# A change to a kernel

A Trainium2 kernel in raw Bass. Each change is traced through the code before it is run; then its result is given, and at the end why.

## The inputs

The reference program's inputs, by name, type and shape:

~~~text
L0_attn_x: float32 [2, 1024, 512]
L0_attn_Wq: float32 [512, 512]
L0_attn_bq: float32 [512]
L0_attn_Wk: float32 [128, 512]
L0_attn_bk: float32 [128]
L0_attn_Wv: float32 [128, 512]
L0_attn_bv: float32 [128]
L0_attn_Wo: float32 [512, 512]
L0_attn_bo: float32 [512]
L0_ffn_gate_w: float32 [1408, 512]
L0_ffn_up_w: float32 [1408, 512]
L0_ffn_down_w: float32 [512, 1408]
L0_ffn_gate_s: float32 [1408]
L0_ffn_up_s: float32 [1408]
L0_ffn_down_s: float32 [512]
~~~

## The kernel

This version passes the check below. Parts that the changes do not touch are left out, as marked.

~~~python
import itertools
from contextlib import ExitStack
import numpy as np
import concourse.bass as bass
import concourse.mybir as mybir
F32 = mybir.dt.float32
F32R = mybir.dt.float32r
BF16 = mybir.dt.bfloat16
ALU = mybir.AluOpType
ACT = mybir.ActivationFunctionType
AX = mybir.AxisListType
B, T, D = 2, 1024, 512
NKV, HD, F = 8, 16, 1408
KT = D // 128
FI = F // 128
# ... lines 16 to 21 left out
NC_ = 16 * len(KPART)
class Count:
    def __init__(self, sem):
        self.sem, self.v, self.after = sem, 0, {}
    def next(self, key=None, n=1):
        self.v += n
        self.after[key] = self.v
        return self.sem, n
    def at(self, key=None):
        return self.sem, self.after.get(key, 1)
# ... lines 32 to 34 left out
    def wait_ge(self, sem, value):
        if value > self.passed.get(sem, 0):
            self.passed[sem] = value
            self.e.wait_ge(sem, value)
# ... lines 39 to 47 left out
def post_ln_layer(nc, xT_d, x_d, wqk_d, wv_d, bqk_d, bv_d, wo_d, bo_d, wf_d, gs_d, us_d, ds_d,
# ... lines 49 to 54 left out
    with ExitStack() as ctx:
# ... lines 56 to 62 left out
        ds = sb("ds", [128, 512])
# ... lines 64 to 69 left out
        st = sb("st", [128, 4, 6])
        mv = sb("mv", [128, 4, 2])
        ve = sb("ve", [128, 2, 4])
# ... lines 73 to 81 left out
        A = sb("A", [128, 17152])
# ... lines 83 to 93 left out
        wf = A[:, 0:16896].rearrange("p (i j c) -> p i j c", i=FI, j=3)
# ... lines 95 to 97 left out
        def at(name, off, shape, dt=F32):
            return nc.alloc_sbuf_tensor_at(name, shape, dt, offset=base + off)
# ... lines 100 to 107 left out
        wh = [at(f"wh{m}", p, [128, KT, 128], F32R)
              for m, p in enumerate((84608, in_a(2048), in_a(0), in_a(512), 82560))]
# ... lines 110 to 131 left out
        AT = [Bn[:, o + 1024 * i:o + 1024 * i + 1024] for i in range(6)]
# ... lines 133 to 138 left out
        PV = ctx.enter_context(nc.psum_tensor("PV", [128, 512], F32))
        sg = [at("sg0", 8192, [128, 512])[:, :], at("sg1", 28672, [128, 512])[:, :]]
        hTx = [[at(f"hT{p}{i}", 2048 * (2 * i + j), [128, 512], F32R) for j, p in enumerate("hl")] for i in range(2)]
        x1Tx = [[at(f"x1T{p}{n}", o + 8192 * j, [128, KT, 512], F32R) for j, p in enumerate("hl")]
                for n, o in enumerate((12288, 32 * ((base_a + 8223) // 32) - base))]
        hTz = [[at(f"hz{p}{i}", (12288 + 4096 * i if i < 4 else in_a(12800 + 1024 * (i - 4))) + 2048 * j, [128, 512], F32R)
                for j, p in enumerate("hl")] for i in range(KEPT)]
# ... lines 146 to 148 left out
        wr = [[at(f"wr{i}_{j}", wplace[3 * i + j], [128, 512], F32R) for j in range(3)] for i in range(FI)]
        ath1 = [at(f"ath1{k}", in_a(12800 + 1024 * k), [128, 1024], F32R) for k in range(KT)]
        atl1 = [at(f"atl1{k}", 66176 + 4096 * ((4 + k) % 6), [128, 1024], F32R) for k in range(KT)]
        woh1 = [at(f"woh1{k}", p, [128, 512], F32R)
                for k, p in enumerate((in_a(6160), in_a(6672), 90752, 92800))]
        yt = [at(f"yt{j}", 12288 + 4096 * j, [128, 1024])[:, :] for j in range(2)]
        x1Tf = [at("x1Tf0", 10240, [128, KT, 512]), at("x1Tf1", 36864, [128, KT, 512])]
        hTf = [at(f"hTf{i}", 30720 + 2048 * i, [128, 512])[:, :] for i in range(3)]
        zzf = at("zzf", 30720 + 14336, [128, 4, 512])
        lowsum, lowf = at("lowsum", 80512, [128, 512])[:, :], at("lowf", 78464, [128, 512])[:, :]
        x1 = [x1a[:, :, :], x1b[:, :, :]]
        def zz(x, t):
            return A[:, 512 * t:512 * t + 512] if x else zzf[:, t, :]
        def pair_of(tile, j):
            return tile[:, 2 * j:2 * j + 2, :].rearrange("p j c -> p (j c)")
        def bank(i):
            return PS2[:, i, :] if i < 3 else PV[:, :]
        def cols_of(i, h):
            return [t[:, 512 * h:512 * h + 512] for t in (qraw[i], qrots[i], cosT, sinT)]
        def h_parts(q):
            return hTx[q % 2] if q < 4 * FI - KEPT else hTz[q - 4 * FI + KEPT]
# ... lines 170 to 175 left out
        landed = counts_of("l_", (
            [f"xT{h}{k}" for h in range(2) for k in range(KT)] + [f"wq{m}" for m in range(5)]
            + ["bqk", "swap", "sel", "sin0", "cos0", "sin1", "cos1", "wv", "bv", "id", "wo", "bo", "ds", "gs", "us"]
            + [f"x{b}{part}" for b in range(B) for part in range(4)] + ["xTb0", "xTb1"]
            + [f"wf{i}" for i in range(FI)] + ["wo2", "wo3"]))
# ... lines 181 to 190 left out
        out_out = counts_of("out_out", range(2))
# ... lines 192 to 195 left out
        pe_flag, pe_turn, pe_gate, pe_down = count("pe_flag"), count("pe_turn"), count("pe_gate"), count("pe_down")
# ... lines 197 to 202 left out
        dve_y, dve_st, dve_x1, dve_flag = count("dve_y"), count("dve_st"), count("dve_x1"), count("dve_flag")
        dve_gate, dve_h, dve_x, dve_z = count("dve_gate"), count("dve_h"), count("dve_x"), count("dve_z")
# ... lines 205 to 208 left out
        pool_low, pool_ve, pool_add = count("pool_low"), count("pool_ve"), count("pool_add")
# ... lines 210 to 245 left out
        def pieces(c):
            return [slice(0, 128), slice(128, 512)] if c % 8 == 7 and c < 4 * SPLIT else [slice(0, 512)]
        score_bank = {}
        for c in range(4 * SPLIT):
            for p in range(len(pieces(c))):
                score_bank[c, p] = len(score_bank) % 3
        oldest = len(score_bank)
        last_ring = [oldest % 3, (oldest + 1) % 3, (oldest + 2) % 3, 4, 5]
        for i, (u, g) in enumerate(itertools.product(range(SPLIT, U), crosswise)):
            score_bank[4 * u + g, 0] = last_ring[i % 5]
        def score_tile(i):
            return PS2[:, i, :] if i < 3 else PSA[:, i - 4, :]
        def piece(c, p):
            return c if p == len(pieces(c)) - 1 else (c, p)
        def free_banks(u):
            last = score_bank[4 * u + 2, 0]
            return (last + 1) % 3, last
        def ffn_slots(x):
            if x:
                order = [("turn", 0), ("turn", 1), 0, 1, *range(3, FI + 6), ("out", 0), ("out", 1), FI + 6,
                         ("out", 2), ("out", 3), *range(FI + 7, 4 * FI)]
            else:
                order = [("turn", 0), ("turn", 1)]
                for q in range(4 * FI):
                    tb, i = divmod(q, FI)
                    order += [q, *([("out", 2 * q - 6), ("out", 2 * q - 5)] if q in (3, 4) else ())]
                    order += [("turn", 2 * tb + 2 + (i == 6))] if i in (4, 6) and tb < 3 else []
            slots = {what: (513 + j) % 2 for j, what in enumerate(order)}
            if x:
                slots["turn", 1] = slots["turn", 0]
            return slots
        def stays(x):
            return HELD if x else 4 * FI - 2
        def gate_pairs(x, tb, i, j, k):
            if x:
                return [(wr[i][j][:, 128 * k:128 * k + 128], t[:, k, :]) for t in x1Tx[tb % 2]]
            return [(wf[:, i, j, 128 * k:128 * k + 128], x1Tf[tb % 2][:, k, :])]
        def gate_bank(x, q, j):
            if x and q == 2:
                return PS2[:, score_bank[4 * U - 3 + j, 0], :]
# ... lines 286 to 291 stand in the diff
            w = Once(e)
            bank_free, slot_free = [None] * 6, [None] * 2
            first_half_free = [None] * 2
            def clear(point):
                if point:
                    w.wait_ge(*point)
            def product(ps, b, m, h, k, first, last, done=None):
                if b == 0 and m in (0, 4):
                    w.wait_ge(*landed[f"wq{m}"].at())
                    w.wait_ge(*landed[f"xT{h}{k}"].at())
                    pairs = [(wqk[:, m, k, :], xT[:, h, k, :])]
                elif b == 0:
                    w.wait_ge(*pool_split.at(("x0", h, k)))
                    w.wait_ge(*pool_split.at(("w0", m)))
                    pairs = [(v[m][:, k, :], t[4 * h + k][:, :]) for v, t in ((wh0, xh0), (wl0, xh0), (wh0, xl0))]
                else:
                    w.wait_ge(*pool_split.at(("x", h)))
                    w.wait_ge(*pool_split.at(("w", m)))
                    hi, lo = xh[4 * h + k][:, :], xl[:, h, k, :]
                    pairs = [(wh[m][:, k, :], hi), (wl[m][:, k, :], hi), (wh[m][:, k, :], lo)]
                for i, (v, t) in enumerate(pairs):
                    end = i == len(pairs) - 1
                    op = e.matmul(ps, v, t, start=first and i == 0, stop=last and end)
                    if end and done:
                        op.then_inc(*done)
            def fill(i, h, *ks):
                for k in ks:
                    done = pe_first.next((i, h)) if k == KT - 1 else None
                    product(PSA[:, 2 * i + h, :], 0, (4, 0)[i], h, k, k == 0, k == KT - 1, done)
            def swap_pairs(i, h, ps):
                w.wait_ge(*act_ev.at(("first", i, h)))
                w.wait_ge(*landed["swap"].at())
                e.matmul(ps, swap, cols_of(i, h)[0], start=True, stop=True).then_inc(*pe_swap.next((i, h)))
            def pick(i, h, m0, ps, point):
                w.wait_ge(*point)
                w.wait_ge(*act_pick.at("sel"))
                c = slice(512 * h, 512 * h + 512)
                e.matmul(ps, sel[:, m0, :], hi_r[i][:, c], start=True, stop=False)
                e.matmul(ps, sel[:, m0 + 1, :], lo_r[i][:, c], start=False, stop=True).then_inc(
                    *pe_pick.next((i, h, m0)))
            def project_half(j, h, i, ks):
                b, m = jobs[j]
                clear(bank_free[i])
                for k in ks:
                    done = pe_proj.next((b, m, h)) if k == KT - 1 else None
                    product(bank(i), b, m, h, k, k == 0, k == KT - 1, done)
                if ks[-1] == KT - 1:
                    bank_free[i] = act_ev.at((b, m, h))
            def value_rows(b, t, i):
# ... lines 341 to 348 left out
                c = slice(128 * (t % 4), 128 * (t % 4) + 128)
                for k in range(KT):
                    op = e.matmul(bank(i)[:, c], xT[:, h, k, c], wv[:, k, :], start=(k == 0), stop=(k == KT - 1))
# ... lines 352 to 376 left out
            def scores(u, g, p=0):
# ... lines 378 to 388 left out
                rows = slice(64 * (g // 2), 64 * (g // 2) + NC_ + 2)
                e.matmul(score_tile(i)[:, cols], Kt[n % 3][rows, 128 * kt:128 * kt + 128],
                         Qt[n % 3][rows, g % 2, 512 * qh + cols.start:512 * qh + cols.stop], start=True, stop=True).then_inc(
# ... lines 392 to 410 left out
            def out_project(x, b, t2, banks, frees):
                for j in range(2):
                    t = 2 * t2 + j
                    ps = banks[j]
                    clear(frees[j])
                    c = slice(128 * t, 128 * t + 128)
                    for k in range(KT):
                        if b == 0:
                            w.wait_ge(*pool_split.at(("at", k)))
                            w.wait_ge(*pool_split.at(("wo", k)))
                            pairs = [(ath[k][:, c], woh[:, k, :]), (atl[k][:, c], woh[:, k, :]),
                                     (ath[k][:, c], wol[:, k, :])]
                        elif x:
                            w.wait_ge(*dve_parts.at(("rows", k)))
                            w.wait_ge(*dve_parts.at(("out", k)))
                            pairs = [(ath1[k][:, c], woh1[k][:, :]), (atl1[k][:, c], woh1[k][:, :]),
                                     (ath1[k][:, c], wol[:, k, :])]
                        else:
                            w.wait_ge(*landed["wo2"].at())
                            w.wait_ge(*pool_at.at(4 + k))
                            pairs = [(AT[(4 + k) % 6][:, c], wo[:, k, :])]
                        for i, (t_, v) in enumerate(pairs):
                            op = e.matmul(ps, t_, v, start=(k == 0 and i == 0),
                                          stop=(k == KT - 1 and i == len(pairs) - 1))
# ... lines 435 to 440 left out
                e.matmul(slot_pair(s)[0:1, 0, 0:1], lowb[:, :], ones[:, :], start=True, stop=True).then_inc(*pe_flag.next())
                slot_free[s], first_half_free[s] = dve_flag.at("flag"), None
            def turn_rows(x, tb, pair):
                s = ffn_slots(x)["turn", 2 * tb + pair]
                ps = slot_pair(s)
                b, t2 = tb // 2, 2 * (tb % 2) + pair
                clear(slot_free[s])
                w.wait_ge(*dve_x1.at((x and b == 1, b, t2)))
                w.wait_ge(*landed["id"].at())
                for j in range(2):
                    for k in range(KT):
                        op = e.transpose(ps[:, j, 128 * k:128 * k + 128], x1[b][:, 2 * t2 + j, 128 * k:128 * k + 128],
                                         ident[:, :])
                op.then_inc(*pe_turn.next((x, tb, pair)))
                slot_free[s] = (dve_x if x else act_x).at(("turn", tb, pair))
            def gate_products(x, q, first, last):
                tb, i = divmod(q, FI)
                if first == 0 and not (x and q == 2):
                    clear(slot_free[ffn_slots(x)[q]])
                if first == 0:
                    if x and tb:
                        w.wait_ge(*dve_x.at(("x", tb, 1)))
                        w.wait_ge(*dve_x.at(("x", tb, 3)))
                    else:
                        for pair in range(2):
                            w.wait_ge(*(dve_x if x else act_x).at(("turn", tb, pair)))
                    if x:
                        w.wait_ge(*wr_in[i, 0].at())
                steps = [(j, k, m) for j in range(2) for k in range(KT) for m in range(2 if x else 1)]
                for j, k, m in steps[first:last]:
                    if x and q == 2 and (k, m) == (0, 0):
                        w.wait_ge(*act_exp.at(4 * U - 3 + j))
                    v, t = gate_pairs(x, tb, i, j, k)[m]
                    op = e.matmul(gate_bank(x, q, j), v, t, start=(k == 0 and m == 0),
                                  stop=(k == KT - 1 and m == (1 if x else 0)))
                if last >= len(steps):
# ... lines 477 to 493 stand in the diff
                tb, i = divmod(q, FI)
                if q == 0:
                    w.wait_ge(*act_exp.at(4 * U - 1))
                    w.wait_ge(*act_pv.at(2 * NG - 1))
                    if x:
                        w.wait_ge(*dve_gate.at((x, 2)))
                for t in range(4):
                    if i == 0 and tb > 0:
                        w.wait_ge(*dve_z.at((x, "scale", tb - 1, t)))
                    down_tile(x, q, t, pe_down.next((x, q)) if t == 3 else None)
            def feed_forward(x):
                series = fill_series() if x else {}
                done = 0
                bank_free[4], bank_free[5] = first_half_free[0], slot_free[0]
                for u in range(SPLIT, U):
                    for g in crosswise:
                        scores(u, g)
                    if x and u in (SPLIT, SPLIT + 2):
                        turn_rows(x, 0, (u - SPLIT) // 2)
                    for _ in range(series.get(u, 0)):
                        gate_products(x, 0, done, done + 1)
                        done += 1
                    weigh(u - 1)
                slot_free[0], first_half_free[0] = bank_free[5], None
                if x:
                    gate_products(x, 1, 0, 4)
                weigh(U - 1)
                if x:
                    gate_products(x, 1, 4, 16)
                    gate_products(x, 2, 0, 16)
                    gate_products(x, 3, 0, 16)
                    down(x, 0)
                else:
                    for pair in range(2):
                        turn_rows(x, 0, pair)
                for q in range(2 if x else 0, 4 * FI):
                    tb, i = divmod(q, FI)
                    if not x or q >= 4:
                        gate_products(x, q, 0, 16 if x else 8)
                    first_out = FI + 5 if x else 3
                    if q in (first_out, first_out + 1):
                        for t2 in (2 * (q - first_out), 2 * (q - first_out) + 1):
                            s = ffn_slots(x)["out", t2]
                            out_project(x, 1, t2, [PSA[:, 2 * s + j, :] for j in range(2)], [slot_free[s], None])
                            slot_free[s] = dve_y.at((x, 1, 2 * t2 + 1))
                    if not x and i in (4, 6) and tb < 3:
                        turn_rows(x, tb + 1, (4, 6).index(i))
                    if 1 <= q <= stays(x):
# ... lines 542 to 549 stand in the diff
            fill(1, 0, 0, 1)
            swap_pairs(0, 0, bank(0))
            fill(1, 0, 2, 3)
            fill(0, 1, 0, 1)
            swap_pairs(1, 0, bank(2))
            fill(0, 1, 2, 3)
            pick(0, 0, 0, PSA[:, 0, :], dve_lo.at((0, 0)))
            fill(1, 1, 0)
            swap_pairs(0, 1, bank(1))
            for a in range(2):
                pick(1, 0, 2 + 2 * a, bank(2 * a), dve_lo.at((1, 0)))
            fill(1, 1, 1, 2, 3)
            pick(0, 1, 0, PSA[:, 1, :], dve_lo.at((0, 1)))
            bank_free[0:3] = [act_pick.at(("q", 0, 0)), dve_rope.at((0, 1)), dve_pick.at(("q", 0, 1))]
            first_rows = [[act_pick.at(("k", 1)), dve_pick.at(("k", 1)), act_pick.at(("q", 0, 0)), dve_pick.at(("q", 0, 1))],
                          [act_pick.at(("q", 1, 0)), act_pick.at(("q", 1, 1))]]
            w.wait_ge(*act_pick.at(("k", 1)))
            w.wait_ge(*dve_pick.at(("k", 1)))
            w.wait_ge(*act_ev.at(("first", 1, 1)))
            halves = itertools.count()
            def advance(times):
                for _ in range(times):
                    maxima_half(next(halves))
            advance(4)
            swap_pairs(1, 1, bank(3))
            value_rows(0, 0, 0)
            for k in range(7):
                advance(4)
                if k == 4:
                    for a, i in ((0, 2), (1, 3)):
                        pick(1, 1, 2 + 2 * a, bank(i), pool_cs.at("lo"))
                        bank_free[i] = act_pick.at(("q", 1, a))
                if k < 4:
                    value_rows(0, 2 * k + 1, (2 * k + 1) // 4)
                    if 2 * k + 2 < 8:
                        value_rows(0, 2 * k + 2, (2 * k + 2) // 4)
# ... lines 586 to 597 left out
            def background(u):
                at_u, pair = divmod(u, 16), free_banks(u)
                if at_u in project_at:
                    for h, i in enumerate(pair):
# ... lines 602 to 605 left out
                if at_u in out_at:
                    t2 = out_at[at_u]
                    out_project(False, 0, t2, [bank(i) for i in pair], [bank_free[i] for i in pair])
                    for j, i in enumerate(pair):
# ... lines 610 to 634 left out
        def scalar(e):
# ... lines 636 to 658 left out
            def evacuate_raw(j, h, i):
# ... lines 660 to 667 left out
                e.activation(qraw[j % 2][:, 512 * h:512 * h + 512], bank(i), ACT.Identity, bias=bqk[:, m:m + 1]).then_inc(
                    *act_ev.next((b, m, h)))
            def round_half(j, h):
                c = slice(512 * h, 512 * h + 512)
                w.wait_ge(*pool_rope.at((j, "rope")))
                e.copy(qrots[j % 2][:, c].bitcast(F32R), qraw[j % 2][:, c]).then_inc(*act_hi.next((j, h)))
            def exponent(u, g):
                c = 4 * u + g
                for p, cols in enumerate(pieces(c)):
# ... lines 677 to 679 left out
                    e.activation(Pb[c % NP_][:, cols], score_tile(score_bank[c, p])[:, cols], ACT.Exp, scale=0.25).then_inc(
# ... lines 681 to 704 left out
            def gate(x, q):
# ... lines 706 to 709 left out
                if q >= 2:
                    w.wait_ge(*(dve_h if x else dve_gate).at((x, q - 2)))
                e.activation(sg[q % 2], gate_bank(x, q, 0), ACT.Silu, scale=gs[:, i:i + 1]).then_inc(
                    *act_silu.next((x, q)))
            def round_h(q):
# ... lines 715 to 720 left out
                elif q >= 2:
                    w.wait_ge(*pe_down.at((True, q - 2)))
                w.wait_ge(*dve_gate.at((True, q)))
                e.copy(h_parts(q)[0][:, :], sg[q % 2]).then_inc(*act_h.next(q))
# ... lines 725 to 729 left out
            def round_rows(k):
# ... lines 731 to 734 left out
                e.copy(ath1[k][:, :], AT[(4 + k) % 6]).then_inc(*act_parts.next(("rows", k)))
# ... lines 736 to 788 left out
            place(Qt[0][:, 0, 0:512], bank(0), pe_pick.at((1, 0, 2)), ("q", 0, 0))
# ... lines 790 to 799 left out
            for a, i in ((0, 2), (1, 3)):
                place(Qt[0][:, a, 512:1024], bank(i), pe_pick.at((1, 1, 2 + 2 * a)), ("q", 1, a))
# ... lines 802 to 804 left out
            for u in range(SPLIT):
                at_u = divmod(u, 16)
                for g in range(4):
                    exponent(u, g)
                    if g == 2 and at_u in project_at:
                        for h, i in enumerate(free_banks(u)):
# ... lines 811 to 826 left out
        def vector(e):
            w = Once(e)
            before_ln = []
            def turn_pairs(i, h, ps, rc):
# ... lines 831 to 833 left out
                e.tensor_tensor(qrot, ps, sin, ALU.mult).then_inc(*dve_rope.next(("swap", i, h)))
                w.wait_ge(*dve_rope.at(("swap", i, h)))
                w.wait_ge(*pool_cs.at((i, h)))
                e.tensor_tensor(raw, rc, qrot, ALU.add).then_inc(*dve_rope.next((i, h)))
            def low_first(i, h):
                c = slice(512 * h, 512 * h + 512)
# ... lines 840 to 845 left out
            def add_values(b, h, i):
# ... lines 847 to 849 left out
                e.tensor_tensor(
                    Vp[:, b, 4 * h:4 * h + 4, :, 0:HD], bank(i).rearrange("p (t v c) -> p t v c", t=4, v=NKV),
                    bv[:, :].rearrange("p (o v c) -> p o v c", o=1, v=NKV).to_broadcast([128, 4, NKV, HD]),
                    ALU.add).then_inc(*dve_val.next((b, h)))
# ... lines 854 to 878 left out
            def join_max(hh):
                top, rest = nmx[:, hh % 2, 0:16], nmx[:, hh % 2, 16:24]
                for k in (16 * hh + 14, 16 * hh + 15):
                    w.wait_ge(*dve_max[slot_of(k)].at(k))
                e.tensor_tensor(top[:, 0:8], top[:, 0:8], rest, ALU.min).then_inc(*dve_ms.next(("join", hh)))
# ... lines 884 to 902 left out
            def measure_rows(src, points, key):
                for point in points + before_ln:
                    w.wait_ge(*point)
                for j, row in enumerate(src):
                    e.bn_stats(st[:, j, :], row).then_inc(*dve_st.next(("stats", key)))
                w.wait_ge(*dve_st.at(("stats", key)))
                for j in range(len(src)):
                    e.bn_aggr(mv[:, j, :], st[:, j, :]).then_inc(*dve_st.next(("aggr", key)))
            def scale_rows(rows, key, done, done_key):
                w.wait_ge(*pool_ve.at(("pow", key)))
                for j, row in enumerate(rows):
                    e.tensor_scalar(row, row, mv[:, j, 0:1], ve[:, 1, j:j + 1], ALU.subtract, ALU.mult).then_inc(
                        *done.next(done_key))
                before_ln[:] = [done.at(done_key)]
            def rows_of(b, t2):
                return [x1[b][:, 2 * t2 + j, :] for j in range(2)]
# ... lines 919 to 922 left out
            def add_rows(x, b, t2, banks):
                for j, row in enumerate(rows_of(b, t2)):
                    w.wait_ge(*pe_out.at((x, b, 2 * t2 + j)))
                    w.wait_ge(*pool_xb.at((b, 7)))
                    e.tensor_tensor(row, row, banks[j], ALU.add).then_inc(*dve_y.next((x, b, 2 * t2 + j)))
# ... lines 928 to 938 left out
            def turn_blocks(b, t2, y, *points):
# ... lines 940 to 942 left out
                for j in range(2):
                    e.transpose(y[:, 512 * j:512 * j + 512], x1[b][:, 2 * t2 + j, :]).then_inc(
                        *dve_turn.next((2 * b + t2 // 2, t2 % 2)))
            def gate(x, q):
# ... lines 947 to 949 left out
                out = sg[q % 2]
                if not x:
                    free_of_attention()
                    out = hTf[q % 3]
                    if q >= 3:
                        w.wait_ge(*pe_down.at((x, q - 3)))
                e.scalar_tensor_tensor(out=out, in0=gate_bank(x, q, 1), scalar=us[:, i:i + 1], in1=sg[q % 2],
                                       op0=ALU.mult, op1=ALU.mult).then_inc(*dve_gate.next((x, q)))
# ... lines 958 to 962 left out
            def low_h(q):
# ... lines 964 to 969 left out
                elif q >= 2:
                    w.wait_ge(*pe_down.at((True, q - 2)))
                hi, lo = h_parts(q)
                w.wait_ge(*act_h.at(q))
                e.tensor_tensor(lo[:, :], sg[q % 2], hi[:, :].bitcast(F32), ALU.subtract).then_inc(*dve_h.next((True, q)))
            def low_x1(tb, *ks):
                for k in ks:
                    hi, lo = x1Tx[tb % 2]
                    w.wait_ge(*act_x.at(("x", tb, k)))
                    w.wait_ge(*x1_in[tb].at())
                    e.tensor_tensor(lo[:, k, :], lo[:, k, :].bitcast(F32), hi[:, k, :].bitcast(F32),
                                    ALU.subtract).then_inc(*dve_x.next(("x", tb, k)))
            def low_rows(k):
                w.wait_ge(*act_parts.at(("rows", k)))
                e.tensor_tensor(atl1[k][:, :], AT[(4 + k) % 6], ath1[k][:, :].bitcast(F32), ALU.subtract).then_inc(
                    *dve_parts.next(("rows", k)))
            def low_out(k):
                w.wait_ge(*act_parts.at(("out", k)))
                e.tensor_tensor(wol[:, k, :], wo[:, k, :], woh1[k][:, :].bitcast(F32), ALU.subtract).then_inc(
                    *dve_parts.next(("out", k)))
            def scale_down(x, tb):
                w.wait_ge(*pe_down.at((x, tb * FI + FI - 1)))
                w.wait_ge(*landed["ds"].at())
                if x:
                    for i in range(2):
                        for p in range(2):
                            w.wait_ge(*wr_in[i, p].at())
                for t in range(4):
                    if tb >= 1:
                        w.wait_ge(*out_out[t // 2].at((x, tb - 1)))
                    e.tensor_tensor(zz(x, t), bank(t), ds[:, :], ALU.mult).then_inc(*dve_z.next((x, "scale", tb, t)))
            def add_x1(x, tb):
                for t in range(4):
                    w.wait_ge(*dve_z.at((x, "scale", tb, t)))
                    e.tensor_tensor(zz(x, t), zz(x, t), x1[tb // 2][:, 4 * (tb % 2) + t, :], ALU.add).then_inc(
                        *dve_z.next((x, "add", tb)))
                measure_rows([zz(x, t) for t in range(4)], [dve_z.at((x, "add", tb))], (x, "z", tb))
            def last_scale(x, t):
# ... lines 1008 to 1018 stand in the diff
            def last_rows(x, t):
                w.wait_ge(*pool_ve.at((x, "pow", t)))
                e.tensor_scalar(zz(x, t), zz(x, t), mv[:, t, 0:1], ve[:, 1, t:t + 1], ALU.subtract,
                                ALU.mult).then_inc(*dve_out.next((x, 3, t)))
            def feed_forward(x):
                for u in range(SPLIT, U):
                    if x and u in (SPLIT, SPLIT + 2):
                        turn_rows(0, (u - SPLIT) // 2)
                    if u == U - 9:
                        first_norm(x, 0, 3)
                    if x and u in (U - 8, U - 7):
                        turn_blocks(0, u - U + 10, pair_of(wo, u - U + 8), landed["wo2"].at())
                if x:
                    gate(x, 0)
                    gate(x, 1)
                    low_h(0)
                    low_h(1)
                    reciprocal(7)
                    gate(x, 2)
                else:
                    reciprocal(7)
                for q in range(2 if x else 0, 4 * FI):
                    tb, i = divmod(q, FI)
                    if not x or q >= 3:
                        gate(x, q)
                    if x:
                        low_h(q)
                    if tb >= 1 and i == 1:
                        add_x1(x, tb - 1)
                    if tb >= 1 and i == 2:
                        scale_rows([zz(x, t) for t in range(4)], (x, "z", tb - 1), dve_out, (x, tb - 1))
                    if x and q in (8, 9, 19, 20, 30, 31):
                        first = 2 * (q in (9, 20, 31))
                        low_x1(1 + (q >= 19) + (q >= 30), first, first + 1)
                    if x and q in (8, 9):
                        low_rows(q - 8)
                    if x and q == 10:
                        low_rows(2)
                        low_rows(3)
                    if x and 12 <= q < 12 + KT:
                        low_out(q - 12)
                    if x and q == 17:
                        for j in range(2):
                            turn_blocks(1, j, yt[j], pe_gate.at((x, FI - 1)))
                    if x and q == 18:
                        for j in range(2):
                            turn_blocks(1, 2 + j, pair_of(wo, j), pe_out.at((x, 1, 7)))
                    first_out = FI + 5 if x else 3
                    if q in (first_out, first_out + 1):
                        for t2 in (2 * (q - first_out), 2 * (q - first_out) + 1):
                            s = ffn_slots(x)["out", t2]
                            add_rows(x, 1, t2, [PSA[:, 2 * s + j, :] for j in range(2)])
                            first_norm(x, 1, t2)
                    if i == 0 and tb >= 1:
                        scale_down(x, tb - 1)
                w.wait_ge(*landed["ds"].at())
                for point in before_ln:
                    w.wait_ge(*point)
                last_scale(x, 0)
                last_scale(x, 1)
                last_measure(x, 0)
                last_scale(x, 2)
# ... lines 1081 to 1090 stand in the diff
            e.memset(ones[:, :], 1.0).then_inc(*dve_const.next())
            e.memset(half[:, :], -0.5).then_inc(*dve_const.next())
            turn_pairs(0, 0, bank(0), rcos[0])
            low_first(0, 0)
            turn_pairs(1, 0, bank(2), rcos[2])
            place(Kt[0][64:64 + NC_, 0:512], PSA[64:64 + NC_, 0, :], pe_pick.at((0, 0, 0)), ("k", 0))
            low_first(1, 0)
            turn_pairs(0, 1, bank(1), rcos[1])
            low_first(0, 1)
            place(Qt[0][:, 1, 0:512], bank(2), pe_pick.at((1, 0, 4)), ("q", 0, 1))
            place(Kt[0][64:64 + NC_, 512:1024], PSA[64:64 + NC_, 1, :], pe_pick.at((0, 1, 0)), ("k", 1))
            steps = itertools.count()
            for k in range(8 + LEAD):
                maximum(next(steps))
                maximum(next(steps))
                if k in (2, 4):
                    add_values(0, k // 4, k // 4)
            for u in range(SPLIT):
                at_u = divmod(u, 16)
                maximum(next(steps))
                k = next(steps)
                if at_u in norm_at or at_u in out_at or at_u == values_at:
                    maximum(k, (0,))
                    if at_u in norm_at:
                        first_norm(False, 0, norm_at[at_u])
                    if at_u == values_at:
                        for h, i in enumerate(free_banks(u)):
                            add_values(1, h, i)
                    if at_u in out_at:
                        add_rows(False, 0, out_at[at_u], [bank(i) for i in free_banks(u)])
                    maximum(k, (1,))
                else:
                    maximum(k)
                if at_u in recip_at:
                    reciprocal(recip_at[at_u])
                if at_u == (15, 0):
# ... lines 1127 to 1143 left out
        def gpsimd(e):
            w = Once(e)
            def cosines(i, h, dst):
# ... lines 1147 to 1149 left out
                e.tensor_tensor(dst, raw, cos, ALU.mult).then_inc(*pool_cs.next((i, h)))
# ... lines 1151 to 1168 left out
            def rope(j):
# ... lines 1170 to 1176 left out
                e.tensor_tensor(raw, raw, cosT, ALU.mult).then_inc(*pool_rope.next((j, "cos")))
                e.tensor_tensor(qrot, qrot, sinT, ALU.mult).then_inc(*pool_rope.next((j, "sin")))
                w.wait_ge(*pool_rope.at((j, "sin")))
                e.tensor_tensor(raw, raw, qrot, ALU.add).then_inc(*pool_rope.next((j, "rope")))
# ... lines 1181 to 1205 left out
                split(AT[k], ath[k][:, :], atl[k][:, :], ("at", k))
            def split_wo(k, u):
                w.wait_ge(*landed["wo"].at())
                w.wait_ge(*pe_proj.at((1, 3, 1)))
                w.wait_ge(*pe_pv.at(u - 1))
                split(wo[:, k, :], woh[:, k, :], wol[:, k, :], ("wo", k))
            def add_bo(b, u):
                w.wait_ge(*landed["bo"].at())
                w.wait_ge(*pe_pv.at(u - 1))
                for t in range(8):
                    w.wait_ge(*landed[f"x{b}{t // 2}"].at())
                    e.tensor_tensor(x1[b][:, t, :], x1[b][:, t, :], bo, ALU.add).then_inc(*pool_xb.next((b, t)))
            def divide(kc):
                w.wait_ge(*rec_in.at(kc))
                w.wait_ge(*num_in[kc % 2].at(kc))
                e.tensor_tensor(AT[kc % 6], AT[kc % 6], RB, ALU.mult).then_inc(*pool_at.next(kc))
            def add_low(i, u):
                low = wf[:, i].rearrange("p j c -> p (j c)").bitcast(mybir.dt.uint16).rearrange(
                    "p (j c two) -> p j c two", j=3, two=2)
                w.wait_ge(*landed[f"wf{i}"].at())
                w.wait_ge(*pe_pv.at(u - 1))
                if i == 0:
                    w.wait_ge(*pe_out.at((False, 0, 7)))
                for j in range(3):
                    if (i, j) == (0, 0):
                        e.tensor_copy(lowsum, low[:, j, :, 0]).then_inc(*pool_low.next((i, j)))
                        continue
                    w.wait_ge(*pool_low.at((i, j - 1) if j else (i - 1, 2)))
                    e.tensor_copy(lowf, low[:, j, :, 0]).then_inc(*pool_low.next(("part", i, j)))
                    w.wait_ge(*pool_low.at(("part", i, j)))
                    e.tensor_tensor(lowsum, lowsum, lowf, ALU.add).then_inc(*pool_low.next((i, j)))
            def spread_of(n, key):
                w.wait_ge(*dve_st.at(("aggr", key)))
                w.wait_ge(*dve_const.at())
                e.tensor_scalar(ve[:, 0, 0:n], mv[:, 0:n, 1], 1e-5, None, ALU.add).then_inc(*pool_ve.next(("eps", key)))
                w.wait_ge(*pool_ve.at(("eps", key)))
# ... lines 1242 to 1253 stand in the diff
                spread_of(2, (False, 0, 3))
                divide(7)
                for q in range(2 if x else 0, 4 * FI):
                    tb, i = divmod(q, FI)
                    if tb >= 1 and i == 1:
                        spread_of(4, (x, "z", tb - 1))
                    first_out = FI + 5 if x else 3
                    if q in (first_out, first_out + 1):
                        for t2 in (2 * (q - first_out), 2 * (q - first_out) + 1):
                            spread_of(2, (x, 1, t2))
                last_add(x, 0)
                last_add(x, 1)
                last_spread(x, 0)
# ... lines 1267 to 1272 stand in the diff
            cosines(1, 0, rcos[2])
            cosines(0, 1, rcos[1])
            w.wait_ge(*dve_lo.at((0, 1)))
            low_w(1)
            low_x(0, 1)
            raw, qrot, cos, sin = cols_of(1, 1)
            w.wait_ge(*pe_swap.at((1, 1)))
            w.wait_ge(*act_ev.at("swapped"))
            w.wait_ge(*landed["sin1"].at())
            e.tensor_tensor(raw, raw, cos, ALU.mult).then_inc(*pool_cs.next("cos"))
            e.tensor_tensor(qrot, qrot, sin, ALU.mult).then_inc(*pool_cs.next("sin"))
            w.wait_ge(*pool_cs.at("sin"))
            e.tensor_tensor(raw, raw, qrot, ALU.add).then_inc(*pool_cs.next("rope"))
            w.wait_ge(*act_hi.at(("first", 1, 1)))
            e.tensor_tensor(lo_r[1][:, 512:1024], raw, hi_r[1][:, 512:1024].bitcast(F32), ALU.subtract).then_inc(
                *pool_cs.next("lo"))
            low_x(2, 3, 4, 5, 6, 7)
            low_w(2)
            low_w(3)
            w.wait_ge(*dve_ms.at(("turn", 0)))
            rope(0)
            for u in range(SPLIT):
                at_u = divmod(u, 16)
                if at_u in norm_at:
                    spread_of(2, (False, 0, norm_at[at_u]))
                if u % 8 == 3 and apart(steps_done(u) // 16 - 1):
                    split_max(steps_done(u) // 16 - 1)
                if at_u in project_at:
                    rope(project_at[at_u])
                if at_u in divide_at:
                    divide(divide_at[at_u])
                if at_u in rope_end:
                    j, what = rope_end[at_u]
                    if what == "rope":
                        w.wait_ge(*dve_ms.at(("turn", steps_done(u) // 16 - 1)))
                        rope(j)
# ... lines 1309 to 1338 left out
        def sync(e):
# ... lines 1340 to 1345 left out
            def load_angles(h):
                c = slice(512 * h, 512 * h + 512)
# ... lines 1348 to 1392 left out
            def finish(u):
                if u % 8 == 7:
# ... lines 1395 to 1397 left out
                    rows = slice(128 * (kv % 2), 128 * (kv % 2) + 128)
                    w.wait_ge(*act_pv.at(h))
                    e.dma_start(vscr[b * 4 + kv // 2, rows, 512 * qh:512 * qh + 512], pvs[h % 2]).then_inc(
# ... lines 1401 to 1421 left out
            def copy_weights(i, part, *points):
                w.wait_ge(*landed[f"wf{i}"].at())
                for point in points:
                    w.wait_ge(*point)
                for j in ((0, 1), (2,))[part]:
                    e.dma_start(wr[i][j][:, :].bitcast(F32), wf[:, i, j]).then_inc(*wr_in[i, part].next(n=16))
# ... lines 1428 to 1440 left out
            def store(x, tb, t, point, key):
                w.wait_ge(*point)
                t0 = 512 * tb + 128 * t
                e.dma_start(out_d[t0:t0 + 128, :], zz(x, t)).then_inc(*out_out[t // 2].next(key, 16))
            def feed_forward(x):
# ... lines 1446 to 1492 left out
                w.wait_ge(*out_out[0].at((x, 3, 1)))
                w.wait_ge(*out_out[1].at((x, 3, 3)))
# ... lines 1495 to 1520 left out
            for u in range(SPLIT):
# ... lines 1522 to 1537 left out
                if at_u == (0, 0):
                    for name, dst, src in (("wo", wo[:, :, :], wo_d), ("bo", bo, bo_d), ("ds", ds[:, :], ds_d),
                                           ("gs", gs[:, :], gs_d), ("us", us[:, :], us_d)):
                        load(dst, src, name)
                if at_u in x_at:
                    b, part = x_at[at_u]
                    t = slice(2 * part, 2 * part + 2)
                    load(x1[b][:, t, :], x_d[b][:, t, :], f"x{b}{part}")
# ... lines 1546 to 1554 left out
                for i in ffn_at.get(at_u, ()):
# ... lines 1556 to 1562 left out
                    load(wf[:, i], wf_d[:, i], f"wf{i}")
# ... lines 1564 to 1600 left out
def kernel(**inputs):
# ... lines 1602 to 1608 left out
    rows = lambda v, n=128: np.ascontiguousarray(np.broadcast_to(v[None, :], (n, v.shape[0])))
# ... lines 1610 to 1615 left out
    arrays = {
# ... lines 1617 to 1621 left out
        "bv": rows(g["L0_attn_bv"]),
        "wo": g["L0_attn_Wo"].T.reshape(KT, 128, D).transpose(1, 0, 2),
        "bo": rows(g["L0_attn_bo"]),
        "wf": np.stack([wgu(g["L0_ffn_gate_w"]), wgu(g["L0_ffn_up_w"]),
# ... lines 1626 to 1628 left out
        "ds": rows(g["L0_ffn_down_s"]),
# ... lines 1630 to 1643 left out
~~~

## The check

Each version is built for the chip and then run in the instruction-level simulator with its race detector on. The run must end, and the outputs must be finite and agree with the reference within bounds. A version can fail by a data race, a semaphore race, a deadlock, NaN or inf, wrong values, a read of memory that it has not written, or a refusal by the build. The simulator fills memory that was never written with NaN and refuses most reads of bytes that still belong to an earlier tile. The race detector takes semaphore waits and drains, with what follows from them, as order. Queue order serves between TensorE's matmuls and transposes, except in the row-tile case below; on another engine it does not order a compute instruction's write after an earlier compute instruction's read, whatever the distance. It also counts as data races, when nothing orders them, two engines on one PSUM bank and 32-partition quadrant, reads included; two matmuls from different row tiles of one tiling mode into one bank and quadrant; and two Pool instructions in which different Q7 cores both read or both write the same 16 partitions, the cores being counted from each operand's start partition. A wait on an engine's compute instruction covers its earlier compute instructions. Most reads of SBUF or PSUM bytes last written under another tensor's name are refused, padding included.

## Change 1, to the kernel above

~~~diff
--- before.py
+++ after.py
@@ -286,6 +286,8 @@
             return PSA[:, 2 * ffn_slots(x)[q] + j, :]
         def fill_series():
             return {u: 2 for u in range(U - 8, U)}
+        def last_parts(x):
+            return [(bank(3), slice(0, 256)), (gate_bank(x, 4 * FI - 2, 0), slice(256, 512))]
         def steps_done(u):
             return min(2 * LEAD + 16 + 2 * (u + 1), len(stream))
         def tensor(e):
@@ -477,17 +479,18 @@
                     op.then_inc(*pe_gate.next((x, q)))
                     if not (x and q == 2):
                         slot_free[ffn_slots(x)[q]] = dve_gate.at((x, q))
-            def down_tile(x, q, t, done):
+            def down_tile(x, q, t, done, ps=None, c=slice(0, 512), fresh=False):
                 i = q % FI
+                ps = bank(t) if ps is None else ps
                 w.wait_ge(*(dve_h if x else dve_gate).at((x, q)))
                 if x:
                     w.wait_ge(*wr_in[i, 1].at())
-                    pairs = [(v[:, 128 * t:128 * t + 128], wr[i][2][:, :]) for v in h_parts(q)]
+                    pairs = [(v[:, 128 * t:128 * t + 128], wr[i][2][:, c]) for v in h_parts(q)]
                 else:
-                    pairs = [(hTf[q % 3][:, 128 * t:128 * t + 128], wf[:, i, 2, :])]
+                    pairs = [(hTf[q % 3][:, 128 * t:128 * t + 128], wf[:, i, 2, c])]
                 for m, (v, t_) in enumerate(pairs):
                     end = m == len(pairs) - 1
-                    op = e.matmul(bank(t), v, t_, start=(i == 0 and m == 0), stop=(i == FI - 1 and end))
+                    op = e.matmul(ps[:, c], v, t_, start=((i == 0 or fresh) and m == 0), stop=(i == FI - 1 and end))
                 if done:
                     op.then_inc(*done)
             def down(x, q):
@@ -542,8 +545,13 @@
                         down(x, q - 1)
                 rows = range(stays(x), 4 * FI)
                 order = [(t, q) for t in range(2) for q in rows[:-1]] + [(t, 4 * FI - 1) for t in range(2)]
-                for t, q in order + [(t, q) for t in (2, 3) for q in rows]:
+                for t, q in order + [(2, q) for q in rows]:
                     down_tile(x, q, t, pe_down.next((x, "last", t)) if q == 4 * FI - 1 else None)
+                w.wait_ge(*dve_gate.at((x, 4 * FI - 2)))
+                for h, (ps, c) in enumerate(last_parts(x)):
+                    for q in rows:
+                        down_tile(x, q, 3, pe_down.next((x, "last", 3, h)) if q == 4 * FI - 1 else None, ps, c,
+                                  h == 1 and q == rows[0])
             w.wait_ge(*pool_one.at())
             e.matmul(PV[:, :], Vflat[:, 0:128], Vflat[:, 0:512], start=True, stop=True)
             fill(0, 0, 0, 1, 2, 3)
@@ -1008,11 +1016,34 @@
                 w.wait_ge(*pe_down.at((x, "last", t)))
                 w.wait_ge(*out_out[t // 2].at((x, 2)))
                 e.tensor_tensor(zz(x, t), bank(t), ds[:, :], ALU.mult).then_inc(*dve_z.next((x, "scale", 3, t)))
-                if t == 3:
-                    w.wait_ge(*dve_z.at((x, "scale", 3, t)))
-                    e.tensor_tensor(zz(x, t), zz(x, t), x1[1][:, 4 + t, :], ALU.add).then_inc(*dve_z.next((x, "last", t)))
+            def last_first_half(x):
+                c = slice(0, 256)
+                w.wait_ge(*pe_down.at((x, "last", 3, 0)))
+                w.wait_ge(*out_out[1].at((x, 2)))
+                e.tensor_tensor(zz(x, 3), bank(3), ds[:, :], ALU.mult).then_inc(*dve_z.next((x, "scale", 3, 3)))
+                w.wait_ge(*dve_z.at((x, "scale", 3, 3)))
+                e.tensor_tensor(zz(x, 3)[:, c], zz(x, 3)[:, c], x1[1][:, 7, c], ALU.add).then_inc(*dve_z.next((x, "last", 0)))
+                w.wait_ge(*dve_z.at((x, "last", 0)))
+                w.wait_ge(*dve_st.at((x, "aggr", 2)))
+                e.bn_stats(st[:, 2, :], zz(x, 3)[:, c]).then_inc(*dve_st.next((x, "stats", 3)))
+            def last_second_half(x):
+                ps, c = last_parts(x)[1]
+                rest = sg[0][:, c]
+                w.wait_ge(*pe_down.at((x, "last", 3, 1)))
+                if x:
+                    w.wait_ge(*dve_h.at((x, 4 * FI - 2)))
+                e.tensor_tensor(rest, ps[:, c], ds[:, c], ALU.mult).then_inc(*dve_z.next((x, "rest")))
+                w.wait_ge(*dve_z.at((x, "rest")))
+                w.wait_ge(*pool_add.at((x, "last", 3)))
+                e.tensor_tensor(zz(x, 3)[:, c], zz(x, 3)[:, c], rest, ALU.add).then_inc(*dve_z.next((x, "last", 1)))
+                w.wait_ge(*dve_z.at((x, "last", 1)))
+                e.bn_stats(st[:, 3, :], zz(x, 3)[:, c]).then_inc(*dve_st.next((x, "stats", 3)))
+                w.wait_ge(*dve_st.at((x, "stats", 3)))
+                e.bn_aggr(mv[:, 3, :], st[:, 2:4, :]).then_inc(*dve_st.next((x, "aggr", 3)))
+                w.wait_ge(*dve_st.at((x, "aggr", 3)))
+                e.tensor_scalar(ve[:, 0, 3:4], mv[:, 3, 1:2], 1e-5, None, ALU.add).then_inc(*dve_st.next((x, "eps", 3)))
             def last_measure(x, t):
-                w.wait_ge(*(dve_z if t == 3 else pool_add).at((x, "last", t)))
+                w.wait_ge(*pool_add.at((x, "last", t)))
                 e.bn_stats(st[:, t, :], zz(x, t)).then_inc(*dve_st.next((x, "stats", t)))
                 w.wait_ge(*dve_st.at((x, "stats", t)))
                 e.bn_aggr(mv[:, t, :], st[:, t, :]).then_inc(*dve_st.next((x, "aggr", t)))
@@ -1081,10 +1112,11 @@
                 last_measure(x, 1)
                 last_rows(x, 0)
                 last_measure(x, 2)
-                last_scale(x, 3)
-                last_measure(x, 3)
-                for t in range(1, 4):
-                    last_rows(x, t)
+                last_first_half(x)
+                last_rows(x, 1)
+                last_second_half(x)
+                last_rows(x, 2)
+                last_rows(x, 3)
             for i in range(3):
                 for p in (32, 96):
                     e.memset(Kt[i][p:p + 18, :].bitcast(F32), 1.0).then_inc(*dve_const.next())
@@ -1242,12 +1274,17 @@
                 e.tensor_tensor(ve[:, 1, 0:n], ve[:, 0, 0:n], half[:, 0:n], ALU.pow).then_inc(*pool_ve.next(("pow", key)))
             def last_add(x, t):
                 w.wait_ge(*dve_z.at((x, "scale", 3, t)))
-                e.tensor_tensor(zz(x, t), zz(x, t), x1[1][:, 4 + t, :], ALU.add).then_inc(*pool_add.next((x, "last", t)))
+                c = slice(256 * (t == 3), 512)
+                e.tensor_tensor(zz(x, t)[:, c], zz(x, t)[:, c], x1[1][:, 4 + t, c], ALU.add).then_inc(
+                    *pool_add.next((x, "last", t)))
             def last_spread(x, t):
-                w.wait_ge(*dve_st.at((x, "aggr", t)))
-                e.tensor_scalar(ve[:, 0, t:t + 1], mv[:, t, 1:2], 1e-5, None, ALU.add).then_inc(
-                    *pool_ve.next((x, "eps", t)))
-                w.wait_ge(*pool_ve.at((x, "eps", t)))
+                if t == 3:
+                    w.wait_ge(*dve_st.at((x, "eps", t)))
+                else:
+                    w.wait_ge(*dve_st.at((x, "aggr", t)))
+                    e.tensor_scalar(ve[:, 0, t:t + 1], mv[:, t, 1:2], 1e-5, None, ALU.add).then_inc(
+                        *pool_ve.next((x, "eps", t)))
+                    w.wait_ge(*pool_ve.at((x, "eps", t)))
                 e.tensor_tensor(ve[:, 1, t:t + 1], ve[:, 0, t:t + 1], half[:, 0:1], ALU.pow).then_inc(
                     *pool_ve.next((x, "pow", t)))
             def feed_forward(x):
@@ -1267,6 +1304,7 @@
                 last_add(x, 2)
                 last_spread(x, 1)
                 last_spread(x, 2)
+                last_add(x, 3)
                 last_spread(x, 3)
             e.memset(Vflat, 1.0).then_inc(*pool_one.next())
             cosines(0, 0, rcos[0])
~~~

### Trace

1. Hunks in order.
- `last_parts(x)`: PV columns 0:256, and `gate_bank(x, 42, 0)` (a PSA bank) columns 256:512.
- `down_tile`: takes `ps`, `c`, `fresh`; `start` is also set by `fresh`.
- TensorE tail: tile 3 is issued as two halves, with keys `(x,"last",3,h)` on `pe_down` and a new wait on `dve_gate (x,42)`.
- VectorE: `last_first_half` and `last_second_half` touch PV, the PSA bank, `zz(x,3)`, `sg[0]`, `st[:,2:4]`, `mv[:,3]` and `ve[:,0,3]`. The `t == 3` add leaves `last_scale`.
- VectorE order of the tail changes.
- Pool: `last_add(x,3)` on columns 256:512; `last_spread(x,3)` waits on `dve_st (x,"eps",3)`.

2. Numbers. FI = 11 and 4·FI = 44. For x False, `stays` = 42, so rows = [42, 43]. The loop runs `down(x, q-1)` for q up to 42, so PV holds the sum of q = 33..41 on all 512 columns. For x True, rows start at HELD, whose value is left out.

3. Is the split sum right?
- h = 0 has `fresh` False, and q = 42 gives i = 9, so `start` is False. PV[:, 0:256] adds q = 42 and 43 onto the earlier sum, where the bits are set by the group that began at q = 33.
- h = 1 starts fresh at q = 42 in the PSA bank, columns 256:512, and accumulates q = 43.
- VectorE forms `zz = bank(3)*ds` on all columns: the full sum on 0:256 and the partial sum on 256:512.
- The first half gets `x1[1][:,7,c]` from VectorE. The second gets x1 from Pool and `rest = ps*ds` from VectorE.
- The product with `ds` distributes over the two partial sums, so the values agree.
- If HELD were 33 or less, PV[:, 256:512] would be stale for tb = 3. HELD is not printed, and no guess is made.

4. Does TensorE write PV while VectorE reads it? The read waits on `pe_down.at((x,"last",3,0))`, which is attached to the last h = 0 matmul. The h = 1 matmuls go to the PSA bank. Nothing printed writes PV afterwards. The Trainium skill, page "PSUM — Partial Sum Buffer", states that matmuls complete in program order, so this wait also covers q up to 41.

5. Is the PSA bank free for the fresh matmul?
- Its readers are Silu of q = 42 on bank j = 0 and the VectorE `gate` on bank j = 1.
- TensorE now waits on `dve_gate.at((x,42))`. That instruction reads `in1=sg[0]`, which Silu wrote. Its wait on Silu sits in left-out lines 947 to 949, and the passing kernel needs it for that read.
- Slots alternate by position in `order`. Positions of q = 42 and 43 are adjacent in both orders, so q = 43 uses the other slot, and its Silu read is on another bank.
- ScalarE's read of this bank therefore precedes the write.
- VectorE reads it after `pe_down (x,"last",3,1)`.

6. `rest = sg[0][:, 256:512]`, write after earlier reads.
- For x True, the readers after VectorE's `gate(42)` are `round_h(42)` on ScalarE and `low_h(42)` on VectorE. The wait on `dve_h (x,42)` covers `low_h`, which itself waited on `act_h.at(q)`.
- For x False, the reader is VectorE `gate(42)`. TensorE waited on `dve_gate (x,42)` and VectorE waits on the later `pe_down`, so the chain orders it.
- The later read of `rest` is under the name sg0 and follows `dve_z (x,"rest")`.
- Overlap: sg0 spans bytes 8192 to 10240. `hTx` ends at 8192 and `x1Tf0` starts at 10240, so these tensors do not overlap.

7. `zz(x,3)`.
- The scale write waits on `out_out[1] (x,2)`, as `last_scale(x,3)` did.
- VectorE's add on 0:256 waits on the scale. Pool's add on 256:512 waits on the same key, and the columns are disjoint.
- VectorE's second add waits on `pool_add (x,"last",3)`.
- The key `(x,"last",0)` on `dve_z` was not used before, since only `(x,"last",3)` existed there, and that key's one printed user was rewritten.
- Pool's operands all start at partition 0 over 128 partitions, so each core keeps its own 16 partitions.

8. `st`.
- `st[:,2]` was read by `bn_aggr` in `last_measure(x,2)`. The new write waits on `dve_st (x,"aggr",2)`.
- `st[:,3]` was last read by the aggregate of `add_x1(x,2)`, an earlier VectorE instruction, and later VectorE waits cover it.
- The key `(x,"stats",3)` is incremented twice, and `after` keeps the second value. Whether the count is read during emission or from a finished pass, the only wait follows the second increment and is satisfiable.
- `bn_aggr` takes `st[:, 2:4, :]`, shape [128, 2, 6], two equal chunks of 256. It is contiguous, 12 fp32 values in SBUF. The Trainium skill does not say whether this three-dimensional form is accepted, so a refusal stays possible.

9. `mv[:,3]` and `ve[:,0,3]`.
- Their earlier readers were `scale_rows` and Pool's `spread_of(4, (x,"z",2))`.
- `scale_rows` waited on `pool_ve ("pow", key)`, which covers both Pool instructions. The `before_ln` waits cover `scale_rows`.
- VectorE's eps write waits on the aggregate, Pool's pow waits on the eps key, and `last_rows(x,3)` waits on the pow.
- The removed Pool wait on `(x,"aggr",3)` is replaced by this chain.
- `last_rows(x,3)` rewrites zz after the second `bn_stats` read. The wait on `(x,"stats",3)` orders that, and it covers the first `bn_stats` too.

10. Is there a cycle?
- VectorE order: measure 2, first half, rows 1, second half, rows 2, rows 3.
- Pool order: add 2, spread 1, spread 2, add 3, spread 3.
- Spread 2 needs aggregate 2, done before the first half. Add 3 needs scale 3 from the first half. Rows 1 needs pow 1, which is earlier on Pool.
- The second half needs add 3 and TensorE h = 1, which waits only on gates and `dve_h`. Spread 3 needs eps from the second half, and rows 3 comes after it.
- Every wait points backwards, so there is no cycle.

11. The removed key `pe_down (x,"last",3)`. `last_scale` is now called only for t = 0 to 2. A wait on a missing key would fall to the default 1, but no printed line uses it. The store waits in lines 1446 to 1492 are left out; the `dve_out (x,3,t)` keys keep their names and their order 0 to 3.

12. Weighing. No fault is found on the printed lines. The riskiest new access is the fresh matmul into the gate bank of q = 42, closed by `w.wait_ge(*dve_gate.at((x, 4 * FI - 2)))`. Next is the write to `sg[0]`, closed by the `dve_h` wait and the `pe_down` chain. Two points remain open: the shape given to `bn_aggr` and the value of HELD. The forecast is a pass.

Verdict before the run: it passes the check (chance of passing: 80 in 100).

### Result

The version passed the check. It also gave the right result on a Trainium2 chip.

## Why change 1 passed

A near version failed with a data race:

~~~text
PsumBankConflict: PSUM bank conflict (core 0): DVE READ(PV) and the earlier PE WRITE(PV) both use PSUM bank 7, partitions 0-31, and nothing orders them: the earlier instruction is PE instruction #4760 and engine DVE is only synchronized with PE instructions through #4748.
Prior Instruction I-7954 :  PE Matmult out=[dt.float32@PV_set+256:[[512, 128], [1, 256]]] in=[dt.float32r@wr10_2_165_set+256:[[512, 128], [1, 256]], dt.float32r@hzl5_132_set+384:[[512, 128], [1, 128]]] start_tensor_calc=False stop_tensor_calc=True tile_size=(128, 128) tile_position=(0, 0)  update:S[pe_down]++1
[cut]
~~~

From that version to this one (the hunks that bear on the fault; 3 others are left out):

~~~diff
--- before.py
+++ after.py
@@ -287,5 +287,6 @@
         def fill_series():
             return {u: 2 for u in range(U - 8, U)}
-        halves_of_last = (slice(0, 256), slice(256, 512))
+        def last_parts(x):
+            return [(bank(3), slice(0, 256)), (gate_bank(x, 4 * FI - 2, 0), slice(256, 512))]
         def steps_done(u):
             return min(2 * LEAD + 16 + 2 * (u + 1), len(stream))
@@ -479,6 +480,7 @@
                     if not (x and q == 2):
                         slot_free[ffn_slots(x)[q]] = dve_gate.at((x, q))
-            def down_tile(x, q, t, done, c=slice(0, 512)):
+            def down_tile(x, q, t, done, ps=None, c=slice(0, 512), fresh=False):
                 i = q % FI
+                ps = bank(t) if ps is None else ps
                 w.wait_ge(*(dve_h if x else dve_gate).at((x, q)))
                 if x:
@@ -489,6 +491,5 @@
                 for m, (v, t_) in enumerate(pairs):
                     end = m == len(pairs) - 1
-                    op = e.matmul(bank(t)[:, c], v, t_, start=(i == 0 and m == 0),
-                                  stop=(i == FI - 1 and end and c.stop == 512))
+                    op = e.matmul(ps[:, c], v, t_, start=((i == 0 or fresh) and m == 0), stop=(i == FI - 1 and end))
                 if done:
                     op.then_inc(*done)
@@ -547,7 +548,9 @@
                 for t, q in order + [(2, q) for q in rows]:
                     down_tile(x, q, t, pe_down.next((x, "last", t)) if q == 4 * FI - 1 else None)
-                for h, c in enumerate(halves_of_last):
+                w.wait_ge(*dve_gate.at((x, 4 * FI - 2)))
+                for h, (ps, c) in enumerate(last_parts(x)):
                     for q in rows:
-                        down_tile(x, q, 3, pe_down.next((x, "last", 3, h)) if q == 4 * FI - 1 else None, c)
+                        down_tile(x, q, 3, pe_down.next((x, "last", 3, h)) if q == 4 * FI - 1 else None, ps, c,
+                                  h == 1 and q == rows[0])
             w.wait_ge(*pool_one.at())
             e.matmul(PV[:, :], Vflat[:, 0:128], Vflat[:, 0:512], start=True, stop=True)
@@ -1014,17 +1017,27 @@
                 w.wait_ge(*out_out[t // 2].at((x, 2)))
                 e.tensor_tensor(zz(x, t), bank(t), ds[:, :], ALU.mult).then_inc(*dve_z.next((x, "scale", 3, t)))
-            def last_half(x, h):
-                c = halves_of_last[h]
-                z = zz(x, 3)[:, c]
-                w.wait_ge(*pe_down.at((x, "last", 3, h)))
+            def last_first_half(x):
+                c = slice(0, 256)
+                w.wait_ge(*pe_down.at((x, "last", 3, 0)))
                 w.wait_ge(*out_out[1].at((x, 2)))
-                e.tensor_tensor(z, bank(3)[:, c], ds[:, c], ALU.mult).then_inc(*dve_z.next((x, "scale", 3, 3, h)))
-                w.wait_ge(*dve_z.at((x, "scale", 3, 3, h)))
-                e.tensor_tensor(z, z, x1[1][:, 7, c], ALU.add).then_inc(*dve_z.next((x, "last", 3, h)))
-                w.wait_ge(*dve_z.at((x, "last", 3, h)))
+                e.tensor_tensor(zz(x, 3), bank(3), ds[:, :], ALU.mult).then_inc(*dve_z.next((x, "scale", 3, 3)))
+                w.wait_ge(*dve_z.at((x, "scale", 3, 3)))
+                e.tensor_tensor(zz(x, 3)[:, c], zz(x, 3)[:, c], x1[1][:, 7, c], ALU.add).then_inc(*dve_z.next((x, "last", 0)))
+                w.wait_ge(*dve_z.at((x, "last", 0)))
                 w.wait_ge(*dve_st.at((x, "aggr", 2)))
-                e.bn_stats(st[:, 2 + h, :], z).then_inc(*dve_st.next((x, "stats", 3, h)))
-            def last_spread(x):
-                w.wait_ge(*dve_st.at((x, "stats", 3, 1)))
+                e.bn_stats(st[:, 2, :], zz(x, 3)[:, c]).then_inc(*dve_st.next((x, "stats", 3)))
+            def last_second_half(x):
+                ps, c = last_parts(x)[1]
+                rest = sg[0][:, c]
+                w.wait_ge(*pe_down.at((x, "last", 3, 1)))
+                if x:
+                    w.wait_ge(*dve_h.at((x, 4 * FI - 2)))
+                e.tensor_tensor(rest, ps[:, c], ds[:, c], ALU.mult).then_inc(*dve_z.next((x, "rest")))
+                w.wait_ge(*dve_z.at((x, "rest")))
+                w.wait_ge(*pool_add.at((x, "last", 3)))
+                e.tensor_tensor(zz(x, 3)[:, c], zz(x, 3)[:, c], rest, ALU.add).then_inc(*dve_z.next((x, "last", 1)))
+                w.wait_ge(*dve_z.at((x, "last", 1)))
+                e.bn_stats(st[:, 3, :], zz(x, 3)[:, c]).then_inc(*dve_st.next((x, "stats", 3)))
+                w.wait_ge(*dve_st.at((x, "stats", 3)))
                 e.bn_aggr(mv[:, 3, :], st[:, 2:4, :]).then_inc(*dve_st.next((x, "aggr", 3)))
                 w.wait_ge(*dve_st.at((x, "aggr", 3)))
~~~

The weakest place is PV (`bank(3)`, PSUM bank 7 in the message), which VectorE reads while TensorE is still issuing the tail.

In the near version both halves went to `bank(t)[:, c]`. The only wait of `last_half(x, 0)` on TensorE was `pe_down.at((x, "last", 3, h))` with h = 0, so nothing ordered its read of PV against the h = 1 matmuls. The message shows this: the prior instruction I-7954 writes `PV_set+256` over 256 columns and is PE instruction #4760, while VectorE was synchronized only through #4748. The message names the other access only as `DVE READ(PV)`; the one printed read of PV under the h = 0 wait is the `ds` product of the first half.

The columns were disjoint, which does not help. The Trainium skill, "PSUM — Partial Sum Buffer", states that two engines on one bank and quadrant collide even at different addresses, and the message applies the same rule.

Here `last_parts` sends h = 1 to `gate_bank(x, 4 * FI - 2, 0)`, so the last h = 0 matmul is the last write to PV in the tail, and the wait on `(x, "last", 3, 0)` covers it. The borrowed bank is written after `dve_gate.at((x, 4 * FI - 2))`, `fresh` starts its sum, and VectorE reads it after `(x, "last", 3, 1)`. The columns 256:512 left partial in PV are completed by adding `rest`.

The trace in hindsight. Step 4 decided it: the h = 1 matmuls leave PV, so the wait on `(x,"last",3,0)` covers the whole bank. Step 5 closed the borrowed bank. One statement is false: step 10 says that the h = 1 matmuls wait only on gates and `dve_h`, but for x True `down_tile` also has the wait on `wr_in[i, 1]`. The earlier tiles have already passed that wait, so the finding of no cycle stands.

Steps resting on left-out lines: step 3 on the value of HELD, step 5 on the wait for Silu inside VectorE's `gate`, step 11 on the store waits.

The result settles both open doubts: `bn_aggr` on `st[:, 2:4, :]` was built and gave right values, in the simulator and on the chip, and the HELD concern about stale PV columns did not arise on the path that ran.

To carry over. When a matmul output is split by columns so that one part can be read early, check that no later matmul writes the same PSUM bank and quadrant while that read can run; disjoint columns give no protection. If a part moves to another bank, check the wait on that bank's last reader and the start flag of its first matmul.
